# A change to a kernel

A Trainium2 kernel in Tile for eight cores. Each change is traced through the code before it is run; then its result is given, and at the end why.

## The inputs

From the reference program:

~~~python
kernel_name = 'mk_macaron_d1_jaxref_r8_c641a3'
~~~

The reference program's inputs, by name, type and shape, before any split over the cores:

~~~text
L0_attn_x: bfloat16 [4, 1024, 128]
L0_attn_gamma: bfloat16 [128]
L0_attn_w_q: bfloat16 [128, 1024]
L0_attn_w_kv: bfloat16 [128, 2048]
L0_attn_null_kv: bfloat16 [16, 4, 64]
L0_attn_q_scale: bfloat16 [64]
L0_attn_k_scale: bfloat16 [64]
L0_attn_w_out: bfloat16 [1024, 128]
L0_ffn_Wc: bfloat16 [128, 32, 4]
L0_ffn_bc: bfloat16 [32, 4]
L0_ffn_W1: bfloat16 [32, 4, 128, 32]
L0_ffn_b1: bfloat16 [32, 4, 32]
L0_ffn_W2: bfloat16 [32, 4, 128, 32]
L0_ffn_b2: bfloat16 [32, 4, 128]
~~~

## The kernel

This version passes the check below. Parts that the changes do not touch are left out, as marked.

~~~python
import contextlib
import math
import ml_dtypes
import numpy as np
import concourse.bass as bass
from concourse import mybir
from concourse.libnrt import PhysicalAddress, get_dma_mask_from_physical, logical_to_physical_core_id
from concourse.kernels.custom_comms.operand import DstId, remote_transfer
from concourse.kernels.custom_comms.subchip_allgather import NODE, plan
from concourse.masks import make_identity
A = mybir.AluOpType
F = mybir.ActivationFunctionType
AX = mybir.AxisListType
BF = mybir.dt.bfloat16
FP = mybir.dt.float32
NPBF = ml_dtypes.bfloat16
HEADS, DH, N, D = 16, 64, 1024, 128
SLOTS, PAIRS = 8, 4
KR = DH + 6
# ... lines 20 to 28 left out
def _slopes():
    start = 2.0 ** (-(2.0 ** (-(math.log2(HEADS) - 3.0))))
    return np.array([start * start**i for i in range(HEADS)], dtype=np.float32).astype(np.float64)
def _split3(v):
    hi = v.astype(NPBF)
    r = v - hi.astype(np.float64)
    mid = r.astype(NPBF)
    lo = (r - mid.astype(np.float64)).astype(NPBF)
    return np.stack([hi, mid, lo], axis=-1)
# ... lines 38 to 43 stand in the diff
    tab = np.zeros((2, 128, C_END), NPBF)
    p = np.arange(128)
    for h in range(2):
        aug = np.ones((128, PAIRS, 8, 2, 2, 6), NPBF)
        for s in range(SLOTS):
            for u in range(8):
                pos = _split3(sl[2 * s + h] * (128.0 * u + p))
                aug[:, s // 2, u, 0, s % 2, 3:6] = pos
                aug[:, s // 2, u, 1, s % 2, 0:3] = -pos
        tab[h, :, :AUG] = aug.reshape(128, AUG)
        tab[h, :, C_MASK:C_M16] = np.where(p[:, None] > p[None, :], NEG, 0.0).astype(NPBF)
        row = np.arange(128)
        tab[h, :, C_M16:C_SEL] = ((row[:, None] // 2) % 16 == np.arange(16)[None]).astype(NPBF)
        for k in range(2):
            for s in range(SLOTS):
                r = k * 8 + s
                tab[h, r, C_SEL:C_NUL] = ((row // 32 == s // 2) & (row // 16 % 2 == s % 2) & (row % 2 == k)).astype(NPBF)
                tab[h, r, C_NUL : C_NUL + 3] = 1.0
                tab[h, r, C_LM + s % 2] = 1.0
# ... lines 63 to 83 stand in the diff
        for arm in tc.SwitchCoreId([mybir.EngineType.Pool], n=NODE):
            me = plan(2, arm.node_id_4 & 1)[arm.pa.phys]
            tr = []
            for par, w in enumerate(me.writes):
                pa = PhysicalAddress.from_phys(w.dst)
                src, dst = sends(me.rank, par)
                tr.append(
                    remote_transfer(
                        dst_ids=[DstId(rid=pa.rid, pnc=pa.pnc)],
# ... lines 93 to 95 left out
                        dst=dst,
# ... lines 97 to 100 left out
def _send_to_first(tc, nc, x, obuf):
    with tc.collective(replica_groups=GROUPS, shared_outs=[obuf[:]], sems=1, stream="o") as cc:
        (sem,) = cc.sems
        for arm in tc.SwitchCoreId([mybir.EngineType.Pool], n=NODE):
# ... lines 105 to 110 left out
            cc.remote_dma_fused(
                [
                    remote_transfer(
# ... lines 114 to 117 left out
                        dst=obuf[rank].rearrange("(t p) d -> p t d", p=128),
# ... lines 119 to 124 left out
def kernel(tc, ins, outs):
# ... lines 126 to 138 left out
    ):
# ... lines 140 to 154 left out
        ident = cst.tile([128, 128], BF, name="ident")
# ... lines 156 to 162 left out
        tie = cst.tile([128, 512], BF, name="tie")
# ... lines 164 to 176 left out
        KA = cst.tile([128, 2, N], BF, name="KA")
        QA = cst.tile([128, 2, N], BF, name="QA")
# ... lines 179 to 181 left out
        with tc.psum_pool(name="psw", bufs=1) as psw:
            pw = psw.tile([128, 4, 128], BF, name="pw")
            for e in range(4):
                nc.tensor.transpose(pw[:, e, :], w2l[:, e * 128 : (e + 1) * 128], ident[:])
            nc.scalar.copy(w2t[:], pw[:].rearrange("p e d -> p (e d)"))
        with tc.collective(replica_groups=GROUPS, shared_outs=[w1[:], w2[:]], sems=2, stream="w") as cc:
            s1, s2 = cc.sems
            n1 = cc.remote_dma_broadcast_einops(w1[:], w1l[:], remote_sem=s1, repeat="R p f -> S p R f")
            n2 = cc.remote_dma_broadcast_einops(w2[:], w2t[:], remote_sem=s2, repeat="R p f -> S p R f")
# ... lines 191 to 194 left out
        def head_cols(ap2):
            return ap2.rearrange("c (s t d) -> c s t d", t=2, d=DH)[:, :, bass.ds(half, 1), :].rearrange("c s o d -> c s (o d)")
        wkq = cst.tile([128, 2, 512], BF, name="wkq")
        wv = cst.tile([128, 512], BF, name="wv")
        for t, src in (
            (wkq[:, 0], ins["L0_attn_w_kv"][:, 0:1024]),
            (wkq[:, 1], ins["L0_attn_w_q"][:, :]),
            (wv[:], ins["L0_attn_w_kv"][:, 1024:2048]),
        ):
            nc.sync.dma_start(out=t.rearrange("c (s d) -> c s d", d=DH), in_=head_cols(src))
        gam = cst.tile([128, 1], BF, name="gam")
# ... lines 206 to 214 stand in the diff
        for l in range(2):
            for i, nm in enumerate(("q", "k")):
                nc.sync.dma_start(
                    out=qs[64 * l : 64 * l + 64, i : i + 1], in_=ins[f"L0_attn_{nm}_scale"].rearrange("(d o) -> d o", o=1)
                )
        nkv = cst.tile([16, 2, DH], BF, name="nkv")
        nv = ins["L0_attn_null_kv"].rearrange("(s t) (k c) d -> k t s (c d)", t=2, c=2)
        for k in range(2):
            nc.sync.dma_start(
                out=nkv[8 * k : 8 * k + 8].rearrange("s c d -> s (c d)"),
                in_=nv[k, bass.ds(half, 1)].rearrange("o s f -> (o s) f"),
            )
        wo = cst.tile([128, PAIRS, 128], BF, name="wo")
        wov = ins["L0_attn_w_out"].rearrange("(p l t d) m -> l t d p m", l=2, t=2, d=DH)
        for l in range(2):
            nc.sync.dma_start(
                out=wo[64 * l : 64 * l + 64],
                in_=wov[l, bass.ds(half, 1)].rearrange("o d p m -> (o d) p m"),
            )
        for t in (KA, QA):
            nc.sync.dma_start(out=t[64:128].rearrange("p s n -> p (s n)"), in_=zer_dr[:])
        def consts():
            nc.gpsimd.tensor_copy(gamf[:], gam[:])
            nc.gpsimd.memset(NK[:], 0.0)
            nc.gpsimd.memset(pn[:], 0.0)
            nc.gpsimd.memset(ones[:], 1.0)
# ... lines 241 to 247 stand in the diff
            nc.gpsimd.tensor_tensor(c8d[:], qsf[:, 0:1], qsf[:, 1:2], op=A.mult)
            nc.gpsimd.tensor_scalar(c8d[:], c8d[:], 8.0, None, op0=A.mult)
            nc.gpsimd.tensor_copy(c8[0:64], c8d[0:64])
            nsq = cst.tile([16, DH], FP, name="nsq")
            nc.gpsimd.tensor_tensor(nsq[:], nkv[:, 0], nkv[:, 0], op=A.mult)
            nss = cst.tile([16, 1], FP, name="nss")
            w = DH // 2
            while w:
                o = nsq[:, 0:w] if w > 1 else nss[:]
                nc.gpsimd.tensor_tensor(o, nsq[:, 0:w], nsq[:, w : 2 * w], op=A.add)
                w //= 2
            nc.gpsimd.tensor_scalar_max(nss[:], nss[:], 1e-24)
            nmh = cst.tile([16, 1], FP, name="nmh")
            nc.gpsimd.memset(nmh[:], -0.5)
            nc.gpsimd.tensor_tensor(nss[:], nss[:], nmh[:], op=A.pow)
            ntok = cst.tile([16, KR], BF, name="ntok")
            nc.gpsimd.tensor_scalar(ntok[:, 0:DH], nkv[:, 0], nss[:, 0:1], None, op0=A.mult)
            nc.gpsimd.tensor_copy(ntok[:, DH:KR], tab[0:16, C_NUL:C_LM])
            nlm = cst.tile([16, 2], FP, name="nlm")
            nc.gpsimd.tensor_scalar(nlm[:], tab[0:16, C_LM:C_S2], nss[:, 0:1], None, op0=A.mult)
            ntd = cst.tile([16, 2, DH], BF, name="ntd")
            for l in range(2):
                nc.gpsimd.tensor_scalar(ntd[:, l], nkv[:, 0], nlm[:, l : l + 1], None, op0=A.mult)
            nvb = cst.tile([16, DH + 1], BF, name="nvb")
            nc.gpsimd.memset(nvb[:], 1.0)
            nc.gpsimd.tensor_copy(nvb[:, 0:DH], nkv[:, 1])
            bk = bankP([128, 16], BF)
            nc.tensor.transpose(bk[0:KR, :], ntok[:], ident[0:16, 0:16])
            nc.vector.tensor_copy(NK[0:KR, :], bk[0:KR, :])
            bk = bankP([128, 16], BF)
            nc.tensor.transpose(bk[:], ntd[:].rearrange("r l d -> r (l d)"), ident[0:16, 0:16])
            nc.vector.tensor_copy(NKD[:], bk[:])
            bk = bankP([128, DH + 1])
            nc.tensor.matmul(bk[:], lhsT=tab[0:16, C_SEL:C_NUL], rhs=nvb[:], start=True, stop=True)
            vb = cst.tile([128, DH + 1], BF, name="vb")
            nc.vector.tensor_copy(vb[:], bk[:])
            nc.gpsimd.tensor_tensor(
                VN[:].rearrange("r l t d -> r (l t) d"),
                vb[:].unsqueeze(1).broadcast_to((128, 16, DH + 1)),
                tab[:, C_M16:C_SEL].unsqueeze(2).broadcast_to((128, 16, DH + 1)),
                op=A.mult,
            )
# ... lines 290 to 295 stand in the diff
        pn = cst.tile([128, PAIRS, 128], BF, name="pn")
        PNT = cst.tile([128, PAIRS, 128], BF, name="PNT")
        c8 = cst.tile([128, 1], FP, name="c8")
        ones = cst.tile([128, 1], BF, name="ones")
        gamf = cst.tile([128, 1], FP, name="gamf")
        def ffn_banks(ps):
            return [
                lambda shape, dt=FP, tag=tag, n=n: ps.tile(shape, dt, tag=tag, name="b" + tag, bufs=n)
                for tag, n in (("A", 4), ("O", 2), ("P", 2))
            ]
        bankA = bankO = bankP = None
        def layernorm(x, name, twice):
            st = wrk.tile([128, 4, nc.vector.BN_STATS_DIM], FP, name=name + "st")
            mv = wrk.tile([128, 4, 2], FP, name=name + "mv")
# ... lines 310 to 312 left out
            r = wrk.tile([128, 4], FP, name=name + "r")
            if twice:
                nc.scalar.activation(r[:], mv[:, :, 1], F.Ln, scale=1.0 + EPS, bias=epst[:, 1:2])
            else:
                nc.scalar.activation(r[:], mv[:, :, 1], F.Ln, bias=epst[:, 0:1])
            nc.scalar.activation(r[:], r[:], F.Exp, scale=-0.5)
            xh = wrk.tile([128, 4, 128], BF, name=name + "xh")
            for t in range(4):
                nc.vector.tensor_scalar(
                    xh[:, t, :], x[:, t, :], mv[:, t, 0:1], r[:, t : t + 1], op0=A.subtract, op1=A.mult
                )
            return xh
        def transpose4(src, bank):
            for t in range(4):
                nc.tensor.transpose(bank[:, t, :], src[:, t, :], ident[:])
        def ffn(x, out, name):
# ... lines 329 to 338 left out
            for h in range(2):
                c = slice(256 * h, 256 * h + 256)
                nc.tensor.matmul(
# ... lines 342 to 346 left out
                    skip_group_check=True,
# ... lines 348 to 366 left out
            for t in range(4):
                for g in range(4):
                    nc.tensor.matmul(
# ... lines 370 to 374 left out
                        tile_position=(32 * g, 0),
                    )
            for g in range(4):
                eng = nc.vector.tensor_copy if g % 2 == 0 else nc.scalar.copy
                eng(pt2[:, :, 4 * g : 4 * g + 4].rearrange("d e t -> d t e"), gk[g][:])
            rps = wrk.tile([128, 16, 128], BF, name=name + "rps")
            for q in range(4):
                bk = bankA([128, 8, 4, 16])
                nc.tensor.matmul(
# ... lines 384 to 388 left out
                    skip_group_check=True,
                )
                for e in range(8):
                    ee = 8 * q + e
                    nc.tensor.matmul(
# ... lines 394 to 398 left out
                        skip_group_check=True,
# ... lines 400 to 407 left out
            for q in range(4):
# ... lines 409 to 418 left out
                eng = nc.vector.tensor_copy if q % 2 == 0 else nc.scalar.copy
# ... lines 420 to 424 left out
            for h in range(4):
# ... lines 426 to 428 left out
                eng = nc.vector.tensor_copy if h % 2 == 0 else nc.scalar.copy
# ... lines 430 to 435 left out
            for t in range(4):
                for g in range(4):
                    nc.tensor.matmul(
# ... lines 439 to 443 left out
                        tile_position=(0, 32 * g),
                        skip_group_check=True,
                    )
            for t in range(4):
                nc.vector.scalar_tensor_tensor(out[:, t], res[:, t], 0.5, x[:, t], op0=A.mult, op1=A.add)
        x1 = wrk.tile([128, 4, 128], FP, name="x1")
        with tc.psum_pool(name="psf1", bufs=1) as ps:
            bankA, bankO, bankP = ffn_banks(ps)
# ... lines 452 to 454 left out
            xn = layernorm(x1, "at", True)
# ... lines 456 to 458 left out
            nc.vector.tensor_scalar(xTo[:], pt[:].rearrange("p t c -> p (t c)"), gamf[:, 0:1], None, op0=A.mult)
            XT = wrk.tile([128, 2, 512], BF, name="XT")
            _pair_exchange(tc, nc, "x1", XT[:], lambda me, dst: (xTo[:], XT[:, me, :]))
            XTf = XT[:].rearrange("p h c -> p (h c)")
        OT = wrk.tile([128, PAIRS, N], BF, name="OT")
        rl = wrk.tile([128, PAIRS, 2, 2, 4], FP, name="rl")
        part = wrk.tile([128, 2, 4, 128], BF, name="part")
        def out_proj(qb, bk):
            for t in range(4):
                for p in range(PAIRS):
                    c = qb * 512 + t * 128
                    nc.tensor.matmul(
                        bk[:, t, :], lhsT=OT[:, p, c : c + 128], rhs=wo[:, p, :], start=(p == 0), stop=(p == PAIRS - 1)
# ... lines 472 to 484 stand in the diff
                for t in range(8):
                    On = rot.tile([128, 2, DH], BF, name="gOn")
                    c = slice(t * 128, t * 128 + 128)
                    w = c.stop
                    for l in range(2):
                        s = bass.ds(2 * p + l, 1)
                        S = ps.tile([128, 1024], FP, name="gS")
                        Sn = ps.tile([128, 2], FP, name="gSn")
                        for k in range(0, w, 512):
                            e = min(k + 512, w)
                            nc.tensor.matmul(
                                S[:, k:e], lhsT=QA[:, l, c], rhs=KA[:, l, k:e], start=True, stop=e < w, skip_group_check=True
                            )
                        nc.tensor.matmul(
                            S[:, c], lhsT=tab[:, C_MASK:C_M16], rhs=ident[:], start=False, stop=True, skip_group_check=True
                        )
                        nc.tensor.matmul(Sn[:], lhsT=QA[:, l, c], rhs=NK[:].rearrange("r (k s) -> r k s", s=8)[:, :, s].rearrange("r k o -> r (k o)"), start=True, stop=True)
                        m = rot.tile([128, 2], FP, name="gm")
                        nc.vector.tensor_reduce(m[:, 0:1], S[:, 0:w], axis=AX.X, op=A.max)
                        nc.vector.tensor_reduce(m[:, 1:2], Sn[:], axis=AX.X, op=A.max)
                        nm = rot.tile([128, 1], FP, name="gnm")
                        nc.vector.tensor_reduce(nm[:], m[:], axis=AX.X, op=A.max)
                        nc.vector.tensor_scalar(nm[:], nm[:], -1.0, None, op0=A.mult)
                        P = rot.tile([128, 9, 128], BF, name="gP")
                        nc.vector.memset(P[:, t + 1, :], 0.0)
                        nc.scalar.activation(
                            P[:, 0 : t + 1, :].rearrange("q k j -> q (k j)"), S[:, 0:w], F.Exp, bias=nm[:, 0:1]
                        )
                        j = bass.ds(32 * p + 16 * l + 2 * t, 2)
                        nc.scalar.activation(P[:, t + 1, j], Sn[:], F.Exp, bias=nm[:, 0:1])
                        O = ps.tile([128, DH + 1], FP, name="gO")
                        for k in range(t + 2):
                            bt = ps.tile([128, 128], BF, name="gbt")
                            nc.tensor.transpose(bt[:], P[:, k, :], ident[:])
                            PT = rot.tile([128, 128], BF, name="gPT")
                            nc.vector.tensor_copy(PT[:], bt[:])
                            nc.tensor.matmul(
                                O[:],
                                lhsT=PT[:],
                                rhs=vaug[:, k, s, :].rearrange("k o d -> k (o d)") if k <= t else VN[:, l, t, :],
                                start=(k == 0),
                                stop=(k == t + 1),
                            )
                        r = rot.tile([128, 1], FP, name="gr")
                        nc.vector.reciprocal(r[:], O[:, DH : DH + 1])
                        nc.vector.tensor_scalar(On[:, l, :], O[:, 0:DH], r[:, 0:1], None, op0=A.mult)
                    bt = ps.tile([128, 128], BF, name="gbt")
# ... lines 532 to 538 stand in the diff
            def bankO(shape, dt=FP):
# ... lines 540 to 550 stand in the diff
                    bk[:],
                    lhsT=wkq[:, kq, p * 128 : (p + 1) * 128],
                    rhs=XTf[:, c * 512 : (c + 1) * 512],
# ... lines 554 to 578 stand in the diff
                for kq in range(2):
                    sq = dm.pop((p, "sq", c, kq))
                    for u in range(4):
                        nc.tensor.matmul(
                            bk[:, kq, u, :],
                            lhsT=sq[:, u * 128 : (u + 1) * 128],
                            rhs=tab[:, C_S2:C_END],
# ... lines 586 to 624 stand in the diff
                    bk = bankP([128, 8, DH])
                for i in range(2):
                    u = 2 * uu + i
                    nc.tensor.matmul(
                        bk[:, 4 * i : 4 * i + 4, :].rearrange("p a d -> p (a d)"),
                        lhsT=XTf[:, u * 128 : (u + 1) * 128],
                        rhs=wkq[:, :, cols],
                        start=True,
                        stop=True,
                    )
                sq = rot.tile([128, 8, DH], FP, name="sq", bufs=3)
                nc.scalar.activation(sq[:], bk[:], F.Square)
                unit[uu] = (bk, sq)
            def unit_norm(uu):
                bk, sq = unit[uu]
                ss = rot.tile([128, 8], FP, name="ss", bufs=4)
                nc.vector.tensor_reduce(ss[:], sq[:], axis=AX.X, op=A.add)
                nc.vector.tensor_scalar_max(ss[:], ss[:], 1e-24)
                nc.scalar.activation(ss[:], ss[:], F.Ln)
                nc.scalar.activation(ss[:], ss[:], F.Exp, scale=-0.5)
                unit[uu] = (bk, ss)
            def unit_scale(uu):
                bk, rr = unit.pop(uu)
                nc.vector.tensor_tensor(
                    KQB[:, 8 * uu : 8 * uu + 8, 0:DH], bk[:], rr[:].unsqueeze(2).broadcast_to((128, 8, DH)), op=A.mult
                )
            def unit_b(uu, bk=None):
                if bk is None:
                    bk = bankP([128, 2, 2, 2, 128], BF)
                for kq in range(2):
                    for l in range(2):
                        for i in range(2):
                            nc.tensor.transpose(bk[0:KR, kq, l, i, :], KQB[:, 8 * uu + 4 * i + 2 * kq + l, :], ident[:])
                c = slice(uu * 256, uu * 256 + 256)
                nc.vector.tensor_copy(KA[0:KR, :, c], bk[0:KR, 0].rearrange("r l i c -> r l (i c)"))
                nc.vector.tensor_scalar(
                    QA[0:KR, :, c], bk[0:KR, 1].rearrange("r l i c -> r l (i c)"), c8[0:KR, 0:1], None, op0=A.mult
                )
            def null_a(p, qb, bk=None):
                if bk is None:
                    bk = bankP([128, 2, 4, 2])
                dst = pn[:, p, 32 * p : 32 * p + 32].rearrange("q (l t k) -> q l t k", l=2, k=2)[:, :, 4 * qb : 4 * qb + 4, :]
                for t in range(4):
                    c = qb * 512 + t * 128
                    if p == 0:
                        for l in range(2):
                            nc.tensor.matmul(
                                bk[:, l, t, :], lhsT=QA[:, l, c : c + 128], rhs=NK[:, l::8], start=True, stop=True
                            )
# ... lines 674 to 680 stand in the diff
                        )
                if p == 0:
                    nc.scalar.activation(dst, bk[:], F.Exp)
# ... lines 684 to 690 stand in the diff
                if bt is None:
# ... lines 692 to 766 stand in the diff
                        nc.tensor.matmul(
                            O[l][:].rearrange("q t d -> q (t d)"),
                            lhsT=PNT[:, p, :],
                            rhs=VN[:, l, 4 * qb : 4 * qb + 4, :].rearrange("r t d -> r (t d)"),
                            start=True,
                            stop=False,
                            skip_group_check=True,
# ... lines 774 to 788 stand in the diff
                for l in range(2):
                    nc.vector.reciprocal(rl[:, p, qb, l], O[l][:, :, DH])
                    nc.vector.tensor_tensor(
                        On[:, :, l, :],
                        O[l][:, :, 0:DH],
                        rl[:, p, qb, l].unsqueeze(2).broadcast_to((128, 4, DH)),
                        op=A.mult,
                    )
                return On
            def to_ot(p, qb, On):
                bk = bankP([128, 4, 128], BF)
                for t in range(4):
                    nc.tensor.transpose(bk[:, t, :], On[:, t].rearrange("p l d -> p (l d)"), ident[:])
                nc.vector.tensor_copy(OT[:, p, qb * 512 : qb * 512 + 512], bk[:].rearrange("p t c -> p (t c)"))
            extra = {}
            def at(i, f, *a):
# ... lines 805 to 866 stand in the diff
                        f(*a)
                    if pend:
# ... lines 869 to 876 stand in the diff
            ok = wrk.tile([128, 64], BF, name="ok")
            ok1 = wrk.tile([128, 64], FP, name="ok1")
            rlf = rl[:].rearrange("p a b c d -> p (a b c d)")
            nc.vector.tensor_scalar(ok1[:], rlf, 1e-32, None, op0=A.is_ge)
            nc.vector.scalar_tensor_tensor(ok[:], rlf, 1e30, ok1[:], op0=A.is_le, op1=A.mult)
            okb = bankO([1, 64])
            nc.tensor.matmul(okb[:], lhsT=ones[:], rhs=ok[:], start=True, stop=True)
            okf = wrk.tile([1, 1], FP, name="okf")
            nc.vector.tensor_reduce(okf[:], okb[:], axis=AX.X, op=A.add)
# ... lines 886 to 888 left out
        with tc.If(good < 128 * 64):
            with tc.psum_pool(name="psg", bufs=1) as ps:
                guarded(ps)
        rec = wrk.tile([128, 2, 4, 128], BF, name="rec")
        _pair_exchange(
# ... lines 894 to 897 left out
            lambda me, dst: (part[:, dst].rearrange("p t d -> p (t d)"), rec[:, me].rearrange("p t d -> p (t d)")),
        )
        x2 = wrk.tile([128, 4, 128], FP, name="x2")
        nc.vector.tensor_tensor(x2[:], rec[:, 0], rec[:, 1], op=A.add)
        nc.vector.tensor_tensor(x2[:], x2[:], x1[:], op=A.add)
        x3 = wrk.tile([128, 4, 128], BF, name="x3")
        with tc.psum_pool(name="psf2", bufs=1) as ps:
            bankA, bankO, bankP = ffn_banks(ps)
            ffn(x2, x3, "f2")
        obuf = nc.dram_tensor("obuf", [8, 512, 128], BF)
        _send_to_first(tc, nc, x3[:], obuf)
        with tc.If(pid == 0):
            for c in range(4):
                eng = nc.sync if c % 2 == 0 else nc.scalar
# ... lines 912 to 915 left out
~~~

## The check

Each version is built for the chip and then run in the instruction-level simulator with its race detector on. The run must end, and the outputs must be finite and agree with the reference within bounds. A version can fail by a data race, a semaphore race, a deadlock, NaN or inf, wrong values, a read of memory that it has not written, or a refusal by the build. The simulator fills memory that was never written with NaN and refuses most reads of bytes that still belong to an earlier tile. Tile gives a tile its slot at its first write; tiles of one tag take their slots in the order in which the code first writes them, while other ready work may be reordered; a deadlock over slots is found when the kernel is built. The race detector takes semaphore waits and drains, with what follows from them, as order. Queue order serves between TensorE's matmuls and transposes, except in the row-tile case below; on another engine it does not order a compute instruction's write after an earlier compute instruction's read, whatever the distance. It also counts as data races, when nothing orders them, two engines on one PSUM bank and 32-partition quadrant, reads included; two matmuls from different row tiles of one tiling mode into one bank and quadrant; and two Pool instructions in which different Q7 cores both read or both write the same 16 partitions, the cores being counted from each operand's start partition. A wait on an engine's compute instruction covers its earlier compute instructions. Most reads of SBUF or PSUM bytes last written under another tensor's name are refused, padding included.

## Change 1, to the kernel above

~~~diff
--- before.py
+++ after.py
@@ -38,6 +38,7 @@
 AUG = PAIRS * 8 * 2 * 2 * 6
 AUG1 = AUG // PAIRS
 C_MASK, C_M16, C_SEL, C_NUL, C_LM, C_S2, C_END = (AUG + n for n in (0, 128, 144, 272, 278, 280, 282))
+SHIFT = 50.0
 ORDER = (1, 2, 3, 0)
 def _tables():
     sl = _slopes()
@@ -63,21 +64,26 @@
                 tab[h, r, C_NUL + 3 : C_LM] = _split3(np.array(sl[2 * s + h] * (k - 2.0)))
     tab[:, :64, C_S2] = 1.0
     tab[:, 64:, C_S2 + 1] = 1.0
-    bias = np.zeros((2, 128, 2, PAIRS, 2, 16), np.float32)
+    bias = np.zeros((2, 128, PAIRS * 32 + 72), np.float32)
     for h in range(2):
+        key = bias[h, :, PAIRS * 32 : PAIRS * 32 + 64].reshape(128, 8, 8)
         for s in range(SLOTS):
+            slope = sl[2 * s + h] if s >= 2 else 0.0
             for qb in range(2):
-                mid = 512 * qb + 256
-                nul = bias[h, :, 0, s // 2, qb].reshape(128, 2, 4, 2)
-                key = bias[h, :, 1, s // 2, qb].reshape(128, 8, 2)
-                nul[:, s % 2] = sl[2 * s + h] * (np.arange(2) - 2 - mid)
-                key[:, :, s % 2] = sl[2 * s + h] * (128 * np.arange(8) + p[:, None] - mid)
+                mid = 512 * qb + 256 if s == 2 else 512
+                nul = bias[h, :, 32 * (s // 2) + 16 * qb :][:, :16].reshape(128, 2, 4, 2)
+                nul[:, s % 2] = slope * (np.arange(2) - 2 - mid)
+                u = np.arange(4 * qb, 4 * qb + 4)
+                key[:, u, s] = np.exp(slope * (128 * u + p[:, None] - mid))
+            if s == 2:
+                bias[h, :, PAIRS * 32 + 64 : PAIRS * 32 + 68] = np.exp(slope * (128 * np.arange(4) + p[:, None] - 768) + SHIFT)
+                bias[h, :, PAIRS * 32 + 68 :] = np.exp(-512 * slope + SHIFT)
     tie = np.zeros((128, 512), NPBF)
     tie[0] = 1.0
     tie[1:4] = np.tile(_split3(np.linspace(0.0, 1e-6, 32, dtype=np.float32).astype(np.float64)).T, (1, 16))
     oh = np.zeros((128, 32, 64), NPBF)
     oh[np.arange(32), np.arange(32)] = 1.0
-    return tab, tie, oh.reshape(128, 2048), np.zeros((64, 2 * N), NPBF), bias.reshape(2, 128, 256)
+    return tab, tie, oh.reshape(128, 2048), np.zeros((64, 2 * N), NPBF), bias
 def _pair_exchange(tc, nc, name, out, sends):
     with tc.collective(replica_groups=GROUPS, shared_outs=[out], sems=1, stream=name) as cc:
         (sem,) = cc.sems
@@ -206,9 +212,9 @@
         nc.sync.dma_start(out=gam[:], in_=ins["L0_attn_gamma"].rearrange("(d o) -> d o", o=1))
         tab = cst.tile([128, C_END], BF, name="tab")
         nc.sync.dma_start(out=tab[:], in_=tab_dr[bass.ds(half, 1)].rearrange("o p c -> (o p) c"))
-        bias = cst.tile([128, 2, PAIRS, 2, 16], FP, name="bias")
+        bias = cst.tile([128, PAIRS * 32 + 72], FP, name="bias")
         nc.sync.dma_start(
-            out=bias[:].rearrange("p a b c d -> p (a b c d)"),
+            out=bias[:],
             in_=bias_dr[bass.ds(half, 1)].rearrange("o p c -> (o p) c"),
         )
         qs = cst.tile([128, 2], BF, name="qs")
@@ -241,7 +247,9 @@
             nc.gpsimd.tensor_copy(
                 KQB[:, :, DH:KR], tab[:, 0:AUG1].rearrange("p (a b) -> p a b", b=6)
             )
-            nc.gpsimd.memset(vaug[:, :, :, DH : DH + 1], 1.0)
+            nc.gpsimd.tensor_copy(vaug[:, :, :, DH], eb)
+            nc.gpsimd.tensor_copy(vlow[:, :, DH], bias[:, PAIRS * 32 + 64 : PAIRS * 32 + 68])
+            nc.gpsimd.memset(shift[:], -SHIFT)
             nc.gpsimd.memset(c8[:], 1.0)
             qsf = cst.tile([128, 2], FP, name="qsf")
             nc.gpsimd.tensor_copy(qsf[:], qs[:])
@@ -290,6 +298,10 @@
         KQB = cst.tile([128, 32, KR], BF, name="KQB")
         vaug = cst.tile([128, 8, SLOTS, DH + 1], BF, name="vaug")
         NK = cst.tile([128, 16], BF, name="NK")
+        vlow = cst.tile([128, 4, DH + 1], BF, name="vlow")
+        low = bias[:, PAIRS * 32 + 68 :]
+        shift = cst.tile([128, 1], FP, name="shift")
+        eb = bias[:, PAIRS * 32 : PAIRS * 32 + 64].rearrange("p (u s) -> p u s", s=8)
         NKD = cst.tile([128, 16], BF, name="NKD")
         c8d = cst.tile([128, 1], FP, name="c8d")
         VN = cst.tile([128, 2, 8, DH + 1], BF, name="VN")
@@ -472,13 +484,18 @@
                     )
             nc.vector.tensor_copy(part[:, qb], bk[:])
         def guarded(ps):
+            for u in range(8):
+                bk = ps.tile([128, 512], FP, tag="gu", name="guv")
+                nc.tensor.matmul(bk[:], lhsT=XTf[:, u * 128 : (u + 1) * 128], rhs=wv[:], start=True, stop=True)
+                nc.scalar.copy(vaug[:, u, :, 0:DH], bk[:].rearrange("p (s d) -> p s d", d=DH))
+            nc.gpsimd.memset(vaug[:, :, :, DH : DH + 1], 1.0)
             with tc.For_i(0, PAIRS, 1) as p:
                 nc.vector.tensor_copy(
                     KQB[:, :, DH:KR].unsqueeze(1),
                     tab[:, 0:AUG].rearrange("p (q a b) -> p q a b", b=6, q=PAIRS)[:, bass.ds(p, 1)],
                 )
                 for uu in range(4):
-                    unit_a(uu, ps.tile([128, 8, DH], FP, name="gua"), bass.ds(128 * p, 128))
+                    unit_a(uu, ps.tile([128, 8, DH], FP, tag="gu", name="gua"), bass.ds(128 * p, 128))
                     unit_norm(uu)
                     unit_scale(uu)
                     unit_b(uu, ps.tile([128, 2, 2, 2, 128], BF, name="gub"))
@@ -532,7 +549,7 @@
                     nc.tensor.transpose(bt[:], On[:].rearrange("q l d -> q (l d)"), ident[:])
                     nc.vector.tensor_copy(OT[:, bass.ds(p, 1), c].rearrange("r o c -> r (o c)"), bt[:])
             for qb in range(2):
-                out_proj(qb, ps.tile([128, 4, 128], FP, name="gpo"))
+                out_proj(qb, ps.tile([128, 4, 128], FP, tag="gu", name="gpo"))
         with tc.psum_pool(name="psa", bufs=1) as ps:
             def bankS():
                 return ps.tile([128, 512], FP, tag="S", name="bS", bufs=3)
@@ -540,11 +557,24 @@
                 return ps.tile(shape, dt, tag="O", name="bO", bufs=2)
             def bankP(shape, dt=FP):
                 return ps.tile(shape, dt, tag="P", name="bP", bufs=3)
-            def prep_v(u, bk, eng):
+            def v_mm(u, bk):
                 nc.tensor.matmul(bk[:], lhsT=XTf[:, u * 128 : (u + 1) * 128], rhs=wv[:], start=True, stop=True)
-                eng(vaug[:, u, :, 0:DH], bk[:].rearrange("p (s d) -> p s d", d=DH))
+            def v_out(u, bk):
+                nc.vector.tensor_tensor(
+                    vaug[:, u, :, 0:DH],
+                    bk[:].rearrange("p (s d) -> p s d", d=DH),
+                    eb[:, u].unsqueeze(2).broadcast_to((128, SLOTS, DH)),
+                    op=A.mult,
+                )
+            def prep_v(u):
+                bk = bankP([128, 512])
+                v_mm(u, bk)
+                v_out(u, bk)
+            def v_low():
+                for u in range(4):
+                    nc.gpsimd.tensor_scalar(vlow[:, u, 0:DH], vaug[:, u, 2, 0:DH], low[:, u : u + 1], None, op0=A.mult)
             dm = {}
-            def d_proj(p, c, kq, evac=nc.vector.tensor_copy, square=None, bk=None):
+            def d_proj(p, c, kq, square=None, bk=None, on_act=False):
                 if bk is None:
                     bk = bankP([128, 512])
                 nc.tensor.matmul(
@@ -554,25 +584,20 @@
                     start=True,
                     stop=True,
                 )
-                if kq == 0:
-                    if c == 0:
-                        dm[p, "k"] = rot.tile([128, N], BF, name="KT")
-                        dm[p, "q"] = rot.tile([128, N], BF, name="QT")
-                    raw = dm[p, "k"][:, c * 512 : (c + 1) * 512]
-                else:
-                    raw = rot.tile([128, 512], BF, name="qraw")[:]
-                    dm[p, "raw", c] = raw
+                if kq == 0 and c == 0:
+                    dm[p, 0] = rot.tile([128, N], BF, name="KT")
+                    dm[p, 1] = rot.tile([128, N], BF, name="QT")
+                raw = rot.tile([128, 512], BF, name="raw", bufs=5)
+                dm[p, "raw", c, kq] = raw
                 sq = rot.tile([128, 512], BF, name="dsq", bufs=4)
                 dm[p, "sq", c, kq] = sq
                 if square == "psum":
                     nc.scalar.activation(sq[:], bk[:], F.Square)
-                    evac(raw, bk[:])
-                    return
-                evac(raw, bk[:])
+                nc.vector.tensor_copy(raw[:], bk[:])
                 if square == "act":
-                    nc.scalar.activation(sq[:], raw, F.Square)
-                else:
-                    nc.gpsimd.tensor_tensor(sq[:], raw, raw, op=A.mult)
+                    nc.scalar.activation(sq[:], raw[:], F.Square)
+                elif square is None:
+                    nc.gpsimd.tensor_tensor(sq[:], raw[:], raw[:], op=A.mult)
             def d_ss(p, c, bk=None):
                 if bk is None:
                     bk = bankP([128, 2, 4, 2])
@@ -586,39 +611,34 @@
                             start=True,
                             stop=True,
                         )
-                rr = rot.tile([128, 2, 4, 2], FP, name="drr", bufs=5)
-                nc.vector.tensor_scalar_max(rr[:], bk[:], 1e-24)
-                nc.scalar.activation(rr[:], rr[:], F.Ln)
-                nc.scalar.activation(rr[:], rr[:], F.Exp, scale=-0.5)
-                hl = rot.tile([128, 2, 4, 2], BF, name="dhl", bufs=3)
-                nc.vector.tensor_copy(hl[:, 0], rr[:, 1])
-                nc.vector.tensor_tensor(hl[:, 1], rr[:, 1], hl[:, 0], op=A.subtract)
+                ss = rot.tile([128, 2, 4, 2], FP, name="dss", bufs=3)
+                nc.vector.tensor_scalar_max(ss[:], bk[:], 1e-24)
+                nc.scalar.activation(ss[:], ss[:], F.Ln)
+                rr = rot.tile([128, 2, 4, 2], BF, name="drr", bufs=3)
+                nc.scalar.activation(rr[:], ss[:], F.Exp, scale=-0.5)
                 dm[p, "rr", c] = rr
-                dm[p, "hl", c] = hl
-            def d_q(p, c, bk=None):
+            def d_scale(p, c, kq, bk=None):
                 if bk is None:
                     bk = bankP([128, 4, 128])
-                hl = dm.pop((p, "hl", c))
+                rr = dm[p, "rr", c]
                 for u in range(4):
-                    for h in range(2):
-                        for l in range(2):
-                            nc.tensor.matmul(
-                                bk[64 * l : 64 * l + 64, u, :],
-                                lhsT=hl[:, h, u, l : l + 1].broadcast_to((128, DH)),
-                                rhs=ident[:],
-                                start=(h == 0),
-                                stop=(h == 1),
-                                tile_position=(0, 64 * l),
-                                skip_group_check=True,
-                            )
-                nc.vector.scalar_tensor_tensor(
-                    dm[p, "q"][:, c * 512 : (c + 1) * 512],
-                    dm.pop((p, "raw", c)),
-                    c8d[:, 0:1],
-                    bk[:].rearrange("p u c -> p (u c)"),
-                    op0=A.mult,
-                    op1=A.mult,
-                )
+                    for l in range(2):
+                        nc.tensor.matmul(
+                            bk[64 * l : 64 * l + 64, u, :],
+                            lhsT=rr[:, kq, u, l : l + 1].broadcast_to((128, DH)),
+                            rhs=ident[:],
+                            start=True,
+                            stop=True,
+                            tile_position=(0, 64 * l),
+                            skip_group_check=True,
+                        )
+                dst = dm[p, kq][:, c * 512 : (c + 1) * 512]
+                raw = dm.pop((p, "raw", c, kq))
+                spread = bk[:].rearrange("p u c -> p (u c)")
+                if kq == 0:
+                    nc.vector.tensor_tensor(dst, raw[:], spread, op=A.mult)
+                else:
+                    nc.vector.scalar_tensor_tensor(dst, raw[:], c8d[:, 0:1], spread, op0=A.mult, op1=A.mult)
             unit = {}
             def unit_a(uu, bk=None, cols=slice(0, 128)):
                 if bk is None:
@@ -674,7 +694,7 @@
                     else:
                         nc.tensor.matmul(
                             bk[:, :, t, :].rearrange("q l k -> q k l"),
-                            lhsT=dm[p, "q"][:, c : c + 128],
+                            lhsT=dm[p, 1][:, c : c + 128],
                             rhs=NKD[:].rearrange("r (k s) -> r k s", s=8)[:, :, 2 * p : 2 * p + 2],
                             start=True,
                             stop=True,
@@ -684,7 +704,7 @@
                 else:
                     nb = rot.tile([128, 2, 4, 2], FP, name="nb", bufs=2)
                     nc.vector.tensor_tensor(
-                        nb[:], bk[:], bias[:, 0, p, qb].rearrange("q (l t k) -> q l t k", l=2, k=2), op=A.add
+                        nb[:], bk[:], bias[:, 32 * p + 16 * qb : 32 * p + 16 * qb + 16].rearrange("q (l t k) -> q l t k", l=2, k=2), op=A.add
                     )
                     nc.scalar.activation(dst, nb[:], F.Exp)
             def null_b(p, qb, bt=None):
@@ -692,75 +712,81 @@
                     bt = bankP([128, 128], BF)
                 nc.tensor.transpose(bt[:], pn[:, p, :], ident[:])
                 nc.vector.tensor_copy(PNT[:, p, :], bt[:])
-            steps = [(p, qb, u) for p in ORDER for qb in range(2) for u in range(4 * qb + 3, -1, -1)]
+            steps = []
+            for p in ORDER:
+                for qb in range(2):
+                    steps.append((p, qb, ((4 * qb + 1, 0), (4 * qb + 3, 384))))
+                    steps += [(p, qb, ((u, 0),)) for u in (4 * qb + 2, *range(4 * qb, -1, -1))]
             live = {}
             def emit_s(i):
-                p, qb, u = steps[i]
+                p, qb, tiles = steps[i]
                 q0 = qb * 512
-                c0 = max(0, 128 * u - q0)
-                w = 512 - c0
-                diag = 128 * u >= q0
+                banks = [bankS() for _ in range(2)]
+                w = 0
+                diag = [at0 for u, at0 in tiles if u >= 4 * qb]
+                for u, at0 in tiles:
+                    c0 = max(0, 128 * u - q0)
+                    w = at0 + 512 - c0
+                    for l in range(2):
+                        if p > 0:
+                            h = slice(64 * l, 64 * l + 64)
+                            nc.tensor.matmul(
+                                banks[l][:, at0:w],
+                                lhsT=dm[p, 0][h, u * 128 : (u + 1) * 128],
+                                rhs=dm[p, 1][h, q0 + c0 : q0 + 512],
+                                start=True,
+                                stop=True,
+                                tile_position=(64 * l, 0),
+                                skip_group_check=True,
+                            )
+                        else:
+                            nc.tensor.matmul(
+                                banks[l][:, at0:w],
+                                lhsT=KA[:, l, u * 128 : (u + 1) * 128],
+                                rhs=QA[:, l, q0 + c0 : q0 + 512],
+                                start=at0 == 0,
+                                stop=at0 not in diag,
+                                skip_group_check=True,
+                            )
+                if p == 0:
+                    for l in range(2):
+                        for at0 in diag:
+                            nc.tensor.matmul(
+                                banks[l][:, at0 : at0 + 128],
+                                lhsT=ident[:],
+                                rhs=tab[:, C_MASK:C_M16],
+                                start=False,
+                                stop=True,
+                                skip_group_check=True,
+                            )
                 Ps = []
-                banks = [bankS() for _ in range(2)]
-                if p > 0:
-                    for l in range(2):
-                        h = slice(64 * l, 64 * l + 64)
-                        nc.tensor.matmul(
-                            banks[l][:, 0:w],
-                            lhsT=dm[p, "k"][h, u * 128 : (u + 1) * 128],
-                            rhs=dm[p, "q"][h, q0 + c0 : q0 + 512],
-                            start=True,
-                            stop=True,
-                            tile_position=(64 * l, 0),
-                        )
                 for l in range(2):
-                    S = banks[l]
-                    m = diag and p == 0
-                    if p == 0:
-                        nc.tensor.matmul(
-                            S[:, 0:w],
-                            lhsT=KA[:, l, u * 128 : (u + 1) * 128],
-                            rhs=QA[:, l, q0 + c0 : q0 + 512],
-                            start=True,
-                            stop=not m,
-                            skip_group_check=True,
-                        )
-                    if m:
-                        nc.tensor.matmul(
-                            S[:, 0:128],
-                            lhsT=ident[:],
-                            rhs=tab[:, C_MASK:C_M16],
-                            start=False,
-                            stop=True,
-                            skip_group_check=True,
-                        )
                     P = rot.tile([128, 512], BF, name="P", bufs=8)
-                    if p == 0:
-                        nc.scalar.activation(P[:, 0:w], S[:, 0:w], F.Exp)
+                    if early(p, qb, tiles[0][0], l):
+                        nc.scalar.activation(P[:, 0:w], banks[l][:, 0:w], F.Exp, bias=shift[:, 0:1])
                     else:
-                        nc.scalar.activation(
-                            P[:, 0:w],
-                            S[:, 0:w],
-                            F.Exp,
-                            bias=bias[:, 1, p, qb, 2 * u + l : 2 * u + l + 1],
-                            scale=dm[p, "rr", u // 4][:, 0, u % 4, l : l + 1],
-                        )
+                        nc.scalar.activation(P[:, 0:w], banks[l][:, 0:w], F.Exp)
                     if diag and p > 0:
+                        v = P[:].rearrange("p (b c) -> p b c", c=128)[:, 0:1] if len(diag) == 1 else P[:].rearrange(
+                            "p (b c) -> p b c", c=128
+                        )[:, ::3]
                         nc.gpsimd.affine_select(
-                            P[:, 0:128],
-                            P[:, 0:128],
-                            pattern=[[1, 128]],
+                            v,
+                            v,
+                            pattern=[[0, len(diag)], [1, 128]],
                             compare_op=A.is_ge,
                             fill=0.0,
                             base=0,
                             channel_multiplier=-1,
                         )
                     Ps.append(P)
-                live[i] = (Ps, c0)
+                live[i] = Ps
+            def early(p, qb, u, l):
+                return p == 1 and l == 0 and qb == 1 and u < 4
             def emit_pv(i):
-                p, qb, u = steps[i]
-                Ps, c0 = live.pop(i)
-                if u == 4 * qb + 3:
+                p, qb, tiles = steps[i]
+                Ps = live.pop(i)
+                if i == 0 or steps[i - 1][0:2] != (p, qb):
                     O = [bankO([128, 4, DH + 1]) for _ in range(2)]
                     live["O"] = O
                     for l in range(2):
@@ -774,15 +800,18 @@
                         )
                 O = live["O"]
                 for l in range(2):
-                    for t in range(c0 // 128, 4):
-                        nc.tensor.matmul(
-                            O[l][:, t, :],
-                            lhsT=Ps[l][:, t * 128 - c0 : t * 128 - c0 + 128],
-                            rhs=vaug[:, u, 2 * p + l, :],
-                            start=False,
-                            stop=(u == 0),
-                            skip_group_check=True,
-                        )
+                    for u, at0 in tiles:
+                        c0 = max(0, 128 * u - qb * 512)
+                        for t in range(c0 // 128, 4):
+                            c = at0 + t * 128 - c0
+                            nc.tensor.matmul(
+                                O[l][:, t, :],
+                                lhsT=Ps[l][:, c : c + 128],
+                                rhs=vlow[:, u, :] if early(p, qb, u, l) else vaug[:, u, 2 * p + l, :],
+                                start=False,
+                                stop=(u == 0),
+                                skip_group_check=True,
+                            )
             def normalise(p, qb):
                 O = live["O"]
                 On = rot.tile([128, 4, 2, DH], BF, name="On")
@@ -805,62 +834,59 @@
                 extra.setdefault(i, []).append((f, a))
             def start():
                 p = ORDER[0]
-                vk = []
-                def v_mm(u):
-                    bk = bankO([128, 512])
-                    nc.tensor.matmul(bk[:], lhsT=XTf[:, u * 128 : (u + 1) * 128], rhs=wv[:], start=True, stop=True)
-                    vk.append(bk)
-                def v_out(u):
-                    nc.scalar.copy(vaug[:, u, :, 0:DH], vk[u][:].rearrange("p (s d) -> p s d", d=DH))
+                def bank4():
+                    return bankS()[:].rearrange("p (u c) -> p u c", u=4)
                 E = mybir.EngineType
                 with tc.manual_schedule(engines={E.PE, E.Activation, E.DVE}):
+                    d_proj(p, 0, 1, square="psum")
                     d_proj(p, 0, 0, square="act")
-                    d_proj(p, 0, 1, square="psum")
-                    v_mm(0)
-                    v_mm(1)
+                    vk = [bankO([128, 512]) for _ in range(2)]
+                    v_mm(1, vk[0])
+                    v_mm(3, vk[1])
                     d_ss(p, 0)
-                    v_out(0)
-                    d_q(p, 0, bankS()[:].rearrange("p (u c) -> p u c", u=4))
-                    v_out(1)
-                    v_mm(2)
-                    v_mm(3)
+                    v_out(1, vk[0])
+                    d_scale(p, 0, 1, bank4())
+                    d_scale(p, 0, 0, bank4())
+                    v_out(3, vk[1])
                     emit_s(0)
                     null_a(p, 0)
-                    v_out(2)
                     null_b(p, 0)
                     emit_s(1)
-                    v_out(3)
             def d_prep(p, c, i):
                 at(i, d_proj, p, c, 0)
                 at(i, d_proj, p, c, 1)
                 at(i + 2, d_ss, p, c)
-                at(i + 3, d_q, p, c)
+                at(i + 3, d_scale, p, c, 0)
+                at(i + 3, d_scale, p, c, 1)
+            at(-2, prep_v, 2)
+            at(-1, prep_v, 0)
+            d_prep(ORDER[0], 1, -3)
             for u in range(4, 8):
-                at(u - 4, lambda u: prep_v(u, bankP([128, 512]), nc.scalar.copy), u)
-            d_prep(ORDER[0], 1, -2)
+                at(u - 3, prep_v, u)
+            at(1, v_low)
             at(1, null_a, ORDER[0], 1)
             at(2, null_b, ORDER[0], 1)
             for k in range(1, PAIRS):
                 p = ORDER[k]
-                b = 12 * (k - 1)
+                b = 10 * (k - 1)
                 if p > 0:
-                    d_prep(p, 0, b + 3)
-                    d_prep(p, 1, b + 6)
-                at(b + 10, null_a, p, 0)
-                at(b + 11, null_b, p, 0)
-                at(b + 14, null_a, p, 1)
-                at(b + 15, null_b, p, 1)
+                    d_prep(p, 0, b + 2)
+                    d_prep(p, 1, b + 5)
+                at(b + 8, null_a, p, 0)
+                at(b + 9, null_b, p, 0)
+                at(b + 11, null_a, p, 1)
+                at(b + 12, null_b, p, 1)
             for uu in range(4):
-                k = 9 + 6 * uu
+                k = 8 + 5 * uu
                 at(k, unit_a, uu)
                 at(k + 2, unit_norm, uu)
                 at(k + 3, unit_scale, uu)
-                at(k + 5, unit_b, uu)
+                at(k + 4, unit_b, uu)
             if True:
                 start()
                 pend = []
                 n = len(steps)
-                for i in range(-2, n + 3):
+                for i in range(-3, n + 3):
                     if 2 <= i + 2 < n and i >= 0:
                         emit_s(i + 2)
                     for f, a in extra.get(i, []):
@@ -869,8 +895,8 @@
                         to_ot(*pend.pop(0))
                     if 2 <= i <= n + 1:
                         emit_pv(i - 2)
-                        p, qb, u = steps[i - 2]
-                        if u == 0:
+                        p, qb, tiles = steps[i - 2]
+                        if tiles[0][0] == 0:
                             pend.append((p, qb, normalise(p, qb)))
             for qb in range(2):
                 out_proj(qb, bankP([128, 4, 128]))
~~~

### Trace

1. The diff in order.
 - `SHIFT = 50.0`; `_tables` builds `bias` as (2,128,200): null biases at 0:128, key factors at 128:192, shifted factors at 192:196, rescale at 196:200.
 - The `bias` tile and its DMA take 200 columns.
 - `consts` fills `vaug[..., DH]` from `eb`, `vlow[:, :, DH]` from `bias`, and `shift`; new tiles `vlow`, `shift`, views `low`, `eb`.
 - `guarded` rebuilds `vaug`; PSUM tag `gu` is shared by `guv`, `gua`, `gpo`.
 - `prep_v` is split into `v_mm`/`v_out`; `v_low` is new.
 - `d_proj`, `d_ss`, `d_scale`: both K and Q are normalised through a PSUM spread of bf16 `drr`; tags `raw` (5), `dss` (3), `drr` (3).
 - `null_a` takes new indices.
 - `steps`, `emit_s`, `emit_pv`: tiles 4qb+1 and 4qb+3 share a bank; `early` picks `vlow`.
 - `start` and the `at` table are retimed to 10 steps per pair, and the loop begins at -3.

2. Table shapes. `key` reshapes a slice (128,64) with unit inner stride to (128,8,8), so it is a view and the writes reach `bias`. `key[:, u, s]` with a four-entry `u` is (128,4), matching `128 * u + p[:, None] - mid`. For s=7, qb=1, `nul` begins at 32*3+16=112 and ends at 128. The s=2 writes cover 192:196 and 196:200. The tile and DMA agree at 200; the creation of `bias_dr` is left out.

3. Does the factoring keep the value? A weight is now exp(S) times exp(slope*(j-mid)) inside V and in its column 64, while nulls take slope*(k-2-mid) in the exponent. For s>=3 mid is 512 for both halves of the queries, so one factor per key serves both. For s=2, keys below 512 use mid 256, but queries with qb=1 need 768. There `early` is true (p=1, l=0, u<4): P is exp(S-50), and `vlow` is V*exp(slope*(j-256))*exp(-512*slope+50) = V*exp(slope*(j-768)+50). The product matches. Slot 2*1+0=2 matches `vaug[:, u, 2, 0:DH]`.

4. Can it leave the number range? `sl[4]` is 0.177 and `sl[6]` 0.088, so factors lie within about exp(±45). The smallest `vlow` column is exp(-135.8+50), about 6e-38, above the smallest normal bf16. Null at qb=1, s=2 is about exp(-136) and underflows to 0, against at least exp(-45) for the diagonal key: negligible. With normalised scores near ±8, the reciprocal stays around 1e-23 to 1e23, inside the 1e-32..1e30 test. Nothing leaves the range for scales near one.

5. New constants. `eb` is fp32 [128,8,8], copied to a strided bf16 [128,8,8] by Pool, both in SBUF; `shift` is memset; `vlow` column 64 comes from `bias`, columns 0:64 from `v_low`. All of `vlow` is thus written before use provided `v_low` runs in time. `consts` names `vlow`, `eb`, `shift` as closures; its call is left out, but it already needed `NK` and `VN` from the same block.

6. `v_low` timing: it is at i=1, and V tiles 1 and 3 are in `start`, 2 at -2, 0 at -1. First use: steps[6] is (1,1,u=3), consumed at i=8. Other V tiles: 4..7 come at 1..4; steps[3] (u=5,7) is consumed at i=5. No read precedes its write.

7. K/Q timing. `start` makes c=0. `d_prep(ORDER[0], 1, -3)` projects at -3, sums at -1, scales at 0; `emit_s(3)`, the first needing c=1, is at i=1. For k=1, c=0 scales at 5 and `emit_s(10)` is at 8; c=1 scales at 8 and `emit_s(13)` is at 11. For p=0 `unit_b` falls at 12, 17, 22, 27 and `emit_s(30)` at 28. Nulls: `null_a` at 8 follows Q at 5; `null_b` at 9 precedes `emit_pv(10)` at 12. The last pair shifts these by 20 and holds.

8. Pair packing, qb=0: u=1 has c0=128, columns 0:384; u=3 has c0=384, columns 384:512. With qb=1, u=5 and 7 give the same columns. For p>0 each bank `banks[l]` gets only row tile 64*l, so within one step no bank meets two row tiles. The second `start=True` clears bits but not data, and nothing accumulates afterwards.

9. For p=0, could `start=at0 == 0` make the second matmul add onto old data? The Trainium skill on PSUM says the first flagged matmul clears the bits of the whole 2 KiB bank over the quadrants it writes. M is 128, so columns 384:512 are clear and are overwritten; the masks then add at 0 and 384 with their bits set. Closed by `start=at0 == 0`.

10. Causal zeroing for p>0: `[:, ::3]` over four blocks gives blocks 0 and 3, shape [128,2,128], pattern `[[0, 2], [1, 128]]`, keeping column-row >= 0. Single-diagonal steps u=4qb+2 and u=4qb use block 0, pattern `[[0,1],[1,128]]`. All bytes are written by Exp first. `emit_pv` reads c=at0+128t-c0: u=1, t=1 gives 0; u=3, t=3 gives 384; u=0, t=3 gives 384. No column beyond w is read.

11. `d_scale` matmuls use column tiles (0,64l) with K=128, hence one row tile, disjoint quadrants and `start=True` without accumulation. The result is `rr` spread along 64 partitions and indexed by token. The DVE op reads `raw` from SBUF and one PSUM operand; the skill allows one PSUM tensor input. `dm[p, 0]` and `dm[p, 1]` are created in the c=0, kq=0 projection, before any scaling, also in `start` where Q is projected first.

12. Slots in `start`: P holds two projections and the sums; O holds `vk`; S takes two spreads, then `emit_s(0)` takes the third and the first after its DVE read, and `emit_s(1)` follows the Exps. Every release is earlier in the manual order. Later, `raw` holds at most about four of five: at i=5 the c=0 scales are registered before the c=1 projections. A unit holds one P bank for three steps, leaving two for users that release at once. P tiles number 8, while `emit_s(i+2)` stands before `emit_pv(i-2)`: would that lock? The PV of i-2 needs nothing from the new Exp, and other ready work may be reordered, so it frees the slots.

13. O groups: the new test `steps[i - 1][0:2] != (p, qb)` opens O at each pair step; normalising occurs at `tiles[0][0] == 0`, the last step. `start` frees both O banks by `v_out`. Holds.

14. `guarded`: tags `gu`, `gub`, `gS` (2 banks), `gSn`, `gO`, `gbt` make 7 banks. It rewrites V unscaled and column 64 with 1.0 before the loop, as its own bias in `KQB` requires. With one `gu` slot, `unit_scale` ends each `gua` use before the next.

15. Precision: bf16 `drr` replaces the high/low split, costing about 2^-9 relative per factor, a few hundredths at most on a score of 8 and less on typical ones. The numerical bound is not printed, so this is the remaining uncertainty. SBUF growth is small: 520 bytes for `vlow` and a few KiB for `raw`, with `dhl` gone and `drr` halved; the total cannot be formed.

16. No fault was found. The riskiest new access is the p=0 second tile written without a start flag, closed by the bank-wide clear in step 9; next is `vlow`, closed by `at(1, v_low)`. The forecast is a pass, with precision the main residual risk.

Verdict before the run: it passes the check (chance of passing: 82 in 100).

### Result

The version passed the check.

## Why change 1 passed

A near version read memory that it had not written, or went out of bounds:

~~~text
concourse.bass_interp.WorkerFailure: Worker process crashed during simulation: 1 (exit code 1), 2 (exit code 1), 3 (exit code 1), 4 (exit code 1), 5 (exit code 1), 6 (exit code 1), 7 (exit code 1), 8 (exit code 1)
Worker 1 raised RuntimeError: Attempt to read data for sbuf tensor KT_650 (id: 76) accessed memory that's uninitialized
(The other workers' errors are in this exception's `raised`, and on stderr.)
~~~

From that version to this one:

~~~diff
--- before.py
+++ after.py
@@ -745,5 +745,5 @@
                                 lhsT=KA[:, l, u * 128 : (u + 1) * 128],
                                 rhs=QA[:, l, q0 + c0 : q0 + 512],
-                                start=True,
+                                start=at0 == 0,
                                 stop=at0 not in diag,
                                 skip_group_check=True,
@@ -861,5 +861,5 @@
             at(-2, prep_v, 2)
             at(-1, prep_v, 0)
-            d_prep(ORDER[0], 1, -2)
+            d_prep(ORDER[0], 1, -3)
             for u in range(4, 8):
                 at(u - 3, prep_v, u)
@@ -887,5 +887,5 @@
                 pend = []
                 n = len(steps)
-                for i in range(-2, n + 3):
+                for i in range(-3, n + 3):
                     if 2 <= i + 2 < n and i >= 0:
                         emit_s(i + 2)
~~~

The change packs keys 4qb+1 and 4qb+3 into one step, so each pair now takes 10 steps, and `steps[3]` is already `(1, 1, ((5, 0), (7, 384)))`. Its score matmuls read `dm[p, 0]` (KT) at columns 640:768 and 896:1024, and `dm[p, 1]` (QT) at 640:1024. Those columns come only from `d_scale(1, 1, kq)`. The loop calls `emit_s(i + 2)` before the `extra` calls of the same trip, so `emit_s(3)` runs at the top of i=1, and the scaling must stand at i=0 or earlier.

`d_prep(ORDER[0], 1, -3)` projects at -3, takes sums at -1 and scales at 0; `range(-3, n + 3)` makes trip -3 exist.

The near version used `d_prep(ORDER[0], 1, -2)`, which puts both scalings at i=1, after `emit_s(3)` in the code. KT's second half was then unwritten when read, and the run stopped with "sbuf tensor KT_650 (id: 76) accessed memory that's uninitialized". The message does not name the instruction; likely it is the `emit_s(3)` matmul for u=5.

The rule: a read issued before its write in code order gets no dependency on that write, and the simulator refuses most reads of unwritten bytes, as the message shows for this one.

On a chip. No chip run of this version is shown, and a pass in the simulator leaves that open.

The trace in hindsight. The forecast was right. Step 7 decided it: scaling at 0 and "`emit_s(3)`, the first needing c=1, is at i=1", which recounts correctly and is exactly what the near version broke. Step 16 nevertheless ranked the p=0 start flag and `vlow` as riskiest, not this one-trip margin. The start flag did matter: the near version also had `start=True` there, and by step 9's rule that clears the written bits of columns 0:384, so the mask at column 0 would overwrite scores instead of adding to them. That matmul reads `KA` and `QA`, so the message about KT does not report it. The pass settles step 15's doubt about bf16 `drr` for these inputs, and step 12's question whether ten P tiles over five steps lock eight slots; that step rested on reordering by the builder. Step 5 rested on the left-out call of `consts`, step 2 on the left-out creation of `bias_dr`. Whether the `guarded` branch of step 14 executed is not shown.

To carry over. When a change shortens a software-pipelined step list, recompute for each prefetch the trip of its last write against the trip whose emit call first reads it, including which comes first within one trip.
